# A change to a kernel

A Trainium2 kernel in raw Bass. Each change is traced through the code before it is run; then its result is given, and at the end why.

## The inputs

The reference program's inputs, by name, type and shape:

~~~text
x: float32 [8, 512, 512]
ctx_1024: float32 [8, 512, 512]
mask_1x1xSxS2_ik0: int32 [1, 1, 512, 512]
L0_xattn_wq: float32 [512, 512]
L0_xattn_wk: float32 [512, 64]
L0_xattn_wv: float32 [512, 64]
L0_xattn_wo: float32 [512, 512]
L0_ffn_Wr: float32 [512, 8]
L0_ffn_Wg: float32 [8, 512, 256]
L0_ffn_Wu: float32 [8, 512, 256]
L0_ffn_Wd: float32 [8, 256, 512]
L0_ffn_Sg: float32 [512, 512]
L0_ffn_Su: float32 [512, 512]
L0_ffn_Sd: float32 [512, 512]
L0_ffn_expert_bias: float32 [8]
~~~

## The kernel

This version passes the check below. Parts that the changes do not touch are left out, as marked.

~~~python
# ... lines 1 to 4 stand in the diff
import concourse.bass as bass
from concourse import mybir
F32, F32R, I32, U32 = mybir.dt.float32, mybir.dt.float32r, mybir.dt.int32, mybir.dt.uint32
ALU = mybir.AluOpType
ACT = mybir.ActivationFunctionType
P = 128
B, L, D = 8, 512, 512
TOKENS = B * L
TILES = TOKENS // P
TT = L // P
DC = D // P
# ... lines 16 to 21 left out
E, F, FS = 8, 256, 512
FC = F // P
CW = 2 * F + D // FC
VISITS = (TOKENS * 2 + E * (P - 1)) // P
BLOCK = TT * P
BLOCKS = TOKENS // BLOCK
W_SLOTS, X_SLOTS, Y_SLOTS, XN_SLOTS = 4, 8, 3, 4
PAIRS_AHEAD, GATHERS = 4, 4
COLUMNS = 6
SLOTS = E * TOKENS + (VISITS + 1) * P
# ... lines 32 to 37 left out
def tables(nc):
# ... lines 39 to 47 left out
    selector = np.zeros((DC, 32, E), np.float32)
    selector[:, 0:E] = np.eye(E)
    def constant(name, array):
        return nc.inline_tensor(array.astype(np.float32), name=name).ap()
    return dict(
# ... lines 53 to 56 left out
        columns=constant("c_columns", np.concatenate([np.arange(P)[:, None], np.tile(np.arange(E), (P, 1))], 1)),
        selector=constant("c_selector", selector.reshape(P, E)),
# ... lines 59 to 61 left out
def attention_phase(nc, k, x_rows, ctx_rows, mask, wq, wk, wv, wo, x2_rows):
    with ExitStack() as ctx:
# ... lines 64 to 69 left out
        half = sb("half", [P, 1])
# ... lines 71 to 73 left out
        wq_hi, wq_lo = sb("wq_hi", [P, DC, D], F32R), sb("wq_lo", [P, DC, D], F32R)
        wo_hi, wo_lo = sb("wo_hi", [P, DC, D], F32R), sb("wo_lo", [P, DC, D], F32R)
        wkv = sb("wkv", [P, DC, 2 * KV])
        x_in, ctx_in, x_res = sb("x_in", [P, 2, D]), sb("ctx_in", [P, 2, D]), sb("x_res", [P, 2, D])
# ... lines 78 to 101 left out
        names = "const_in kv_in wq_in wo_in mask_in wq_rounded wo_rounded weights_split consts_ready half_ready bias_ready ctx_used "
# ... lines 103 to 108 left out
        s = {n: ctx.enter_context(nc.semaphore("a_" + n)) for n in names.split()}
        x_loaded, ctx_loaded, res_loaded, stored = (
            [ctx.enter_context(nc.semaphore(f"a_{n}{i}")) for i in range(2)] for n in ("x_in", "ctx_in", "x_res", "stored"))
        STATS, XN, XT, Q, KT, WO = ({slot: t for t, slot in enumerate(slots)} for slots in (
# ... lines 113 to 123 left out
        def weigh_steps(part, h):
            g = h // GH - 1
            if g == -1:
                return [(g, c) for c in range(TT)] if h == 0 and part != "first" else [None] * TT
            return {0: [None, (g, 0), None, (g, 1)], 1: [None, (g, 2), None, (g, 3)]}.get(h % GH, [None] * TT)
        def scale_slot(part, h):
            if h == 1 and part != "first":
                return -1
            return h // GH - 1 if h % GH == 2 and h > GH else None
        def turns(first, last):
            order = []
            for h in range(H):
                if h % GH == 0 and not (first and h == 0):
# ... lines 137 to 139 left out
                if h % GH == 1 and not (first and h == 1):
                    order.append(("spread", h // GH - 1))
                if h in WO and not first:
# ... lines 143 to 157 left out
        orders = {"start": start, "first": turns(True, False), "middle": turns(False, False), "last": turns(False, True),
                  "end": [("inverse", -1), ("spread", -1)] + [("wo", t) for t in range(TT)]}
        before = {"first": "start", "middle": "middle", "last": "middle", "end": "last"}
        assert len(orders["middle"]) % 2 == 0 and orders["first"][-2:] == orders["middle"][-2:]
        bank_of_first = {"middle": 0, "last": 0, "first": len(orders["first"]) % 2, "end": len(orders["last"]) % 2}
        bank_of_first["start"] = (bank_of_first["first"] + len(start)) % 2
        def bank(part, kind, i):
            return psum[:, 6 + (bank_of_first[part] + orders[part].index((kind, i))) % 2, :]
        KINDS = {"xT": (TT, 1, "xT_split"), "ctxT": (TT, 1, "ctxT_ready"), "q": (TT, 1, "q_rotated"), "kv": (TT, 1, "kv_read"),
                 "kT": (TT, 1, "kT_ready"), "qT": (H, 0, "qT_ready"), "inverse": (HG, 0, "inverseT_ready"),
                 "spread": (HG, 0, "spread_ready"), "wo": (TT, -1, "x2_ready")}
        def upto(b, kind, i):
            per, ahead, _ = KINDS[kind]
            return b * per + (ahead * per + i + 1)
# ... lines 172 to 174 left out
        def bodies(eng, body):
            body("start", -1, 1)
            body("first", 0, 0)
# ... lines 178 to 182 left out
        with nc.Block() as block:
            @block.sync
            def _(sp):
                for i in range(2):
                    sp.sem_inc(stored[i], 16)
                def load_tile(b, t):
                    wait_count(sp, s["xn_ready"], b * TT + (TT + t - 1))
                    sp.dma_start(x_in[:, t % 2], x_rows[b * TT + (TT + t)]).then_inc(x_loaded[t % 2], 16)
# ... lines 191 to 194 left out
                def store(b, t):
                    sp.wait_ge(s["x2_ready"], b * TT + (t - TT + 1))
                    sp.dma_start(x2_rows[b * TT + (t - TT)], x2[:, t % 2]).then_inc(stored[t % 2], 16)
                def body(part, b, par):
                    if part == "start":
                        for dst, src in ((ident, k["ident"]), (pick_raw, k["pick"]), (rope_q, k["rope_q"]), (rope_k, k["rope_k"])):
                            sp.dma_start(dst[:], src).then_inc(s["const_in"], 16)
# ... lines 202 to 229 left out
            def _(pool):
                def inverse_root(b, t):
                    pool.wait_ge(s["moments_ready"], upto(b, "xT", t))
                    nc.gpsimd.tensor_tensor(rstd[:], moments[:, 1:2], half[:], ALU.pow).then_inc(s["rstd_ready"], 1)
# ... lines 234 to 264 left out
                def body(part, b, par):
                    if part == "start":
                        nc.gpsimd.memset(half[:], -0.5).then_inc(s["half_ready"], 1)
                        pool.wait_ge(s["half_ready"], 1)
# ... lines 269 to 373 left out
            def _(pe):
                pe.wait_ge(s["consts_ready"], 2)
# ... lines 376 to 473 left out
                def body(part, b, par):
# ... lines 475 to 503 left out
                    for h in range(H):
# ... lines 505 to 524 left out
                        if h % GH == 1 and not (part == "first" and h == 1):
# ... lines 526 to 542 left out
            def _(dve):
                def moments_of(b, t):
                    n = upto(b, "xT", t)
                    dve.wait_ge(x_loaded[t % 2], b * 32 + (48 + 16 * (t // 2)))
                    nc.vector.bn_stats(stats[:], x_in[:, t % 2]).then_inc(s["stats_ready"], 1)
                    dve.wait_ge(s["stats_ready"], n)
                    alone(dve, s["passed"])
                    wait_count(dve, s["xn_ready"], n - 1)
                    alone(dve, s["passed"])
                    nc.vector.bn_aggr(moments[:], stats[:]).then_inc(s["aggregated"], 1)
                    dve.wait_ge(s["aggregated"], n)
                    nc.vector.tensor_scalar(moments[:, 1:2], moments[:, 1:2], EPS, None, ALU.add).then_inc(s["moments_ready"], 1)
                def normalise(b, t):
                    n = upto(b, "xT", t)
                    dve.wait_ge(s["rstd_ready"], n)
                    wait_count(dve, s["xT_rounded"], n - 1)
                    nc.vector.tensor_scalar(xn[:], x_in[:, t % 2], moments[:, 0:1], rstd[:, 0:1], ALU.subtract, ALU.mult).then_inc(s["xn_ready"], 1)
                def x_low(part, b, t):
                    dve.wait_ge(s["xT_rounded"], upto(b, "xT", t))
                    nc.vector.tensor_tensor(xT_lo[:, t % 2], bank(part, "xT", t), xT_hi[:, t % 2].bitcast(F32), ALU.subtract).then_inc(s["xT_split"], 1)
                def rotate(src, table, t, heads, cos_part, sin_part):
                    halves = src.rearrange("p (h r d) -> p h r d", h=heads, r=2)
                    cos = table[:, t, 0].unsqueeze(1).broadcast_to([P, heads, DK])
                    sin = table[:, t, 1].rearrange("p (r d) -> p r d", r=2)
                    nc.vector.tensor_tensor(cos_part[:].rearrange("p (h d) -> p h d", h=heads), src.rearrange("p (h d) -> p h d", h=heads), cos, ALU.mult)
                    out = sin_part[:].rearrange("p (h r d) -> p h r d", h=heads, r=2)
                    nc.vector.tensor_tensor(out[:, :, 0], halves[:, :, 1], sin[:, 0].unsqueeze(1).broadcast_to([P, heads, DK // 2]), ALU.mult)
                    return nc.vector.tensor_tensor(out[:, :, 1], halves[:, :, 0], sin[:, 1].unsqueeze(1).broadcast_to([P, heads, DK // 2]), ALU.mult)
# ... lines 571 to 616 left out
                def body(part, b, par):
                    if part == "start":
                        dve.wait_ge(s["const_in"], 64)
                        nc.vector.tensor_copy(ident_r[:], ident[:]).then_inc(s["consts_ready"], 1)
                        nc.vector.tensor_copy(pick[:], pick_raw[:]).then_inc(s["consts_ready"], 1)
                        moments_of(b, 0)
                        normalise(b, 0)
                        dve.wait_ge(s["wq_rounded"], 1)
                        nc.vector.tensor_tensor(wq_lo[:], probs[:, 0], wq_hi[:].bitcast(F32), ALU.subtract).then_inc(s["weights_split"], 1)
                        x_low(part, b, 0)
                        moments_of(b, 1)
                        normalise(b, 1)
                        for t in range(TT):
# ... lines 630 to 636 left out
                            if t + 1 < TT:
                                x_low(part, b, t + 1)
                            turned_k(part, b, par, t)
                            if t + 2 < TT:
                                moments_of(b, t + 2)
                                normalise(b, t + 2)
# ... lines 643 to 653 left out
                    for h in range(H):
                        if h - 1 in WO and part != "first":
# ... lines 656 to 660 left out
                        if h in XT and part != "last":
                            x_low(part, b, XT[h])
# ... lines 663 to 677 left out
                        if h in XN and part != "last":
                            normalise(b, XN[h])
                        if h in STATS and part != "last":
                            moments_of(b, STATS[h])
                bodies(dve, body)
def ffn_phase(nc, k, x2_rows, xn_rows, out_rows, xn_all, out_all, wr, sg, su, sd, expert_bias, wg, wu, wd, pairs, halves, tile_table):
    with ExitStack() as ctx:
# ... lines 685 to 691 left out
        def sem(name):
            return ctx.enter_context(nc.semaphore("b_" + name))
        base = where[0]
        SLOT, MATRIX = 2 * DC * CW * 4, DC * D * 4
        w = put("w", [P, W_SLOTS, 2, DC, CW], F32R)
        raw = put("raw", [P, 3, DC, D], at=base)
        (sg_hi, sg_lo), (su_hi, su_lo), (sd_hi, sd_lo) = (
            [put(f"{n}_{part}", [P, DC, D], F32R, at=base + SLOT + MATRIX * (2 * i + q)) for q, part in enumerate(("hi", "lo"))]
            for i, n in enumerate(("sg", "su", "sd")))
        slot3 = base + 3 * SLOT
        act_half, hidden = put("act_half", [P, 2, BLOCK], at=slot3), put("hidden", [P, 2, BLOCK], at=slot3 + 8 * BLOCK)
        hT_hi, hT_lo = (put(f"hT_{part}", [P, FS // P, BLOCK], F32R, at=slot3 + 16 * BLOCK + MATRIX * q) for q, part in enumerate(("hi", "lo")))
        turned = where[0]
        xT = put("xT", [P, DC, BLOCK])
        xT_half = put("xT_half", [P, 2, 2, DC, BLOCK], F32R)
# ... lines 707 to 710 left out
        x_in, xn, rows = put("x_in", [P, 2 * TT, D]), put("xn", [P, XN_SLOTS, D]), put("rows", [P, X_SLOTS, D])
# ... lines 712 to 717 left out
        columns, selector, router_bias = put("columns", [P, 1 + E]), put("selector", [P, E]), put("router_bias", [P, E])
        router_raw, router = put("router_raw", [P, DC, E]), put("router", [P, DC, 32])
        stats, moments, rstd = put("stats", [P, 6]), put("moments", [P, 2, 2]), put("rstd", [P, 2])
        half = put("half", [P, 1])
        logits, best, best_at, best_f = put("logits", [P, TT, E]), put("best", [P, TT, E]), put("best_at", [P, TT, E], U32), put("best_f", [P, TT, 2])
        chosen, picked, prefix = put("chosen", [P, 2, TT, E]), put("picked", [P, TT, E]), put("prefix", [P, TT + 1, E])
        junk, place, slot_f = put("junk", [P, 2, TT, E]), put("place", [P, 2, TT]), put("slot_f", [P, TT, 2])
        gap, e_gap, gate_sum, gates = put("gap", [P, TT]), put("e_gap", [P, TT]), put("gate_sum", [P, TT]), put("gates", [P, TT, 2])
        token, slot, pair = put("token", [P, TT]), put("slot", [P, 2, TT, 2], I32), put("pair", [P, 2, TT, 2, 2], I32)
        counts_i, n_tiles, ends = put("counts_i", [P, 2, E], I32), put("n_tiles", [P, 2, E]), put("ends", [P, 2, 2, E])
        before, table_f, table = put("before", [P, 2, E]), put("table_f", [P, COLUMNS]), put("table", [P, COLUMNS], I32)
        psum = ctx.enter_context(nc.psum_tensor("b_psum", [P, 8, 512], F32))
# ... lines 730 to 743 stand in the diff
        PER_EXPERT = 2 * 16
        stacked = halves.rearrange("(e c) i p n -> e i p c n", c=DC)
# ... lines 746 to 757 stand in the diff
                def store_out(j, t):
                    sp.wait_ge(s["acc_ready"], TT * j + t + 1)
                    sp.dma_start(out_rows[TT * j + t], x_in[:, TT * (j % 2) + t]).then_inc(acc_stored[t], 16)
                wd_quarters = wd.rearrange("e f d -> e (f d)").rearrange("e (p c d) -> e c p d", p=P, c=DC)
                def load_piece(n):
                    i = n % 2
                    sp.dma_start(w_raw[:, i, 0:F], wg.rearrange("e (c p) f -> (e c) p f", p=P)[n]).then_inc(w_loaded[i], 16)
                    sp.dma_start(w_raw[:, i, F:2 * F], wu.rearrange("e (c p) f -> (e c) p f", p=P)[n]).then_inc(w_loaded[i], 16)
                    sp.dma_start(w_raw[:, i, 2 * F:CW], wd_quarters[n // DC, n % DC]).then_inc(w_loaded[i], 16)
                def store_piece(n):
                    sp.wait_ge(s["w_ready"], n + 1)
                    sp.dma_start(halves[n, 0], w_hi[:, n % 2].bitcast(F32)).then_inc(w_stored[n % 2], 16)
                    sp.dma_start(halves[n, 1], w_lo[:, n % 2].bitcast(F32)).then_inc(w_stored[n % 2], 16)
                    if n + 2 < E * DC:
                        load_piece(n + 2)
# ... lines 773 to 804 stand in the diff
                    row = sp.value_load(entry(n, 1), min_val=0, max_val=SLOTS - P)
                    sp.dma_start(pairs_sb[:, n:n + 1], pairs[bass.ds(row, P)].unsqueeze(1)).then_inc(pair_in[n % PAIRS_AHEAD], 16)
                def load_weights(r):
                    expert = sp.value_load(entry(r, 5), min_val=0, max_val=E - 1)
# ... lines 809 to 815 left out
                for i in range(2):
                    sp.wait_ge(w_stored[i], 32 * E * DC // 2)
                sp.wait_ge(s["split"], 2)
                sp.wait_ge(s["sd_split"], 1)
# ... lines 820 to 826 left out
                for i in range(2):
                    sp.wait_ge(scattered[i], 16 * 2 * TT * BLOCKS // 2)
# ... lines 829 to 831 left out
                for t in range(TT):
                    store_out(BLOCKS - 1, t)
# ... lines 834 to 842 left out
                for r in range(W_SLOTS, E):
# ... lines 844 to 846 left out
            def _(pool):
                def inverse_root(n):
                    pool.wait_ge(s["moments_ready"], n + 1)
                    nc.gpsimd.tensor_tensor(rstd[:, n % 2:n % 2 + 1], moments[:, n % 2, 1:2], half[:], ALU.pow).then_inc(s["rstd_ready"], 1)
                def split_piece(n):
                    pool.wait_ge(w_loaded[n % 2], 48 * (n // 2 + 1))
                    if n >= 2:
                        pool.wait_ge(w_stored[n % 2], 32 * (n // 2))
                    nc.gpsimd.tensor_copy(w_hi[:, n % 2], w_raw[:, n % 2]).then_inc(s["pool_step"], 1)
                    pool.wait_ge(s["pool_step"], n + 1)
                    nc.gpsimd.tensor_tensor(w_lo[:, n % 2], w_raw[:, n % 2], w_hi[:, n % 2].bitcast(F32), ALU.subtract).then_inc(s["w_ready"], 1)
                def scatter(j, t):
                    if t == 0:
                        pool.wait_ge(s["pair_ready"], j + 1)
                    if j == 0 and t == 0:
                        pool.wait_ge(s["slots_clear"], 16)
                    alone(pool, s["passed"])
# ... lines 864 to 872 stand in the diff
                nc.gpsimd.memset(unused[:, :, 1], 0).then_inc(s["clear_ready"], 1)
                inverse_root(2)
                inverse_root(3)
# ... lines 876 to 893 stand in the diff
                        for t in range(1, TT):
                            inverse_root(TT + t)
                        for t in range(TT):
                            scatter(0, t)
                        for n in pieces:
# ... lines 899 to 905 stand in the diff
                def fetch(n):
                    pool.wait_ge(pair_in[n % PAIRS_AHEAD], 16 * (n // PAIRS_AHEAD) + 16)
                    if n >= GATHERS:
                        pool.wait_ge(rows_in[n % GATHERS], 16 * (n // GATHERS))
# ... lines 910 to 912 left out
                    pool.indirect_dma_start(out=rows[:, n % X_SLOTS], out_offset=None, in_=xn_all, in_offset=bass.IndirectOffsetOnAxis(ap=pairs_sb[:, n, 0:1], axis=0),
                                            bounds_check=TOKENS - 1, oob_is_err=False).then_inc(rows_in[n % GATHERS], 16)
                def give(n):
# ... lines 916 to 918 left out
                    if n == 0:
                        for t in range(TT):
                            pool.wait_ge(acc_stored[t], 16 * BLOCKS)
# ... lines 922 to 932 left out
                    if n + X_SLOTS < VISITS:
                        fetch(n + X_SLOTS)
                    give(n)
                for i in range(2):
# ... lines 937 to 943 stand in the diff
                    nc.scalar.activation(hi[:], raw[:, i], ACT.Copy).then_inc(s["rounded"], 1)
                def x_copy(n):
                    j, t = n // TT, n % TT
                    act.wait_ge(s["xT_filled"], n + 1)
                    if t == 0 and j > 0:
                        act.wait_ge(s["part_filled"], j)
                        act.wait_ge(s["xT_split"], TT * j)
                    nc.scalar.activation(xT[:, :, P * t:P * (t + 1)], psum[:, XT + n % 2].rearrange("p (c k) -> p c k", c=DC), ACT.Copy).then_inc(s["xT_copied"], 1)
                def x_high(n):
                    j, t = n // TT, n % TT
                    act.wait_ge(s["xT_copied"], n + 1)
                    if t == 0 and j >= 2:
                        act.wait_ge(s["up_filled"], TT * (j - 1))
                    nc.scalar.activation(xT_half[:, j % 2, 0, :, P * t:P * (t + 1)], xT[:, :, P * t:P * (t + 1)], ACT.Copy).then_inc(s["xT_rounded"], 1)
# ... lines 958 to 970 left out
                    act.wait_ge(s["part_filled"], j + 1)
                    if j > 0:
                        act.wait_ge(s["logits_filled"], j)
                    nc.scalar.activation(part_sb[:], psum[:, VOTES], ACT.Copy).then_inc(s["part_copied"], 1)
# ... lines 975 to 985 stand in the diff
                x_copy(3)
                x_high(3)
                copy_part(0)
                round_weights(sd_hi, 2)
                for j in range(BLOCKS):
                    for f in range(TT):
# ... lines 992 to 998 stand in the diff
                            copy_part(j + 1)
                        h_high(j, f)
                    if j + 1 < BLOCKS:
                        route(j + 1)
# ... lines 1003 to 1033 left out
            def _(pe):
                def x_transposes(n):
                    pe.wait_ge(s["xn_ready"], n + 1)
                    if n >= 2:
                        pe.wait_ge(s["xT_copied"], n - 1)
                    for c in range(DC):
                        last = nc.tensor.transpose(psum[:, XT + n % 2, P * c:P * (c + 1)], xn[:, n % XN_SLOTS, P * c:P * (c + 1)], ident[:])
                    last.then_inc(s["xT_filled"], 1)
# ... lines 1042 to 1045 left out
                def across(j, f, out, hi, lo):
                    for c in range(DC):
                        mm = three(out, hi[:, c, P * f:P * (f + 1)], lo[:, c, P * f:P * (f + 1)], xT_half[:, j % 2, 0, c], xT_half[:, j % 2, 1, c], c == 0, c == DC - 1)
# ... lines 1049 to 1070 left out
                def votes(j):
# ... lines 1072 to 1074 left out
                    for c in range(DC):
                        mm = nc.tensor.matmul(psum[32 * c:32 * (c + 1), VOTES], router[:, c], xT[:, c], start=True, stop=True)
                    mm.then_inc(s["part_filled"], 1)
                def collect(j):
                    pe.wait_ge(s["part_copied"], j + 1)
                    for t in range(TT):
                        mm = nc.tensor.matmul(psum[:, SMALL, E * t:E * (t + 1)], part_sb[:, P * t:P * (t + 1)], selector[:], start=True, stop=True)
                    mm.then_inc(s["logits_filled"], 1)
                def rank(j):
# ... lines 1084 to 1088 left out
                    if j == BLOCKS - 1:
                        mm = nc.tensor.matmul(psum[:, SMALL, COUNTS], ones[:], prefix[:, TT], start=True, stop=True)
                    mm.then_inc(s["rank_filled"], 1)
                def v_x_transposes(n):
# ... lines 1093 to 1097 left out
                    for c in range(DC):
                        last = nc.tensor.transpose(psum[:, XT + n % 2, P * c:P * (c + 1)], rows[:, n % X_SLOTS, P * c:P * (c + 1)], ident[:])
# ... lines 1100 to 1102 left out
                def weights_of(n):
                    pe.wait_ge(s["v_w_there"], pe.value_load(entry(n, 0), min_val=1, max_val=E))
                def half_of(at, i, c, first, last):
                    return w[:, bass.ds(at, 1), i, c, first:last]
                def gate_up(n, at):
# ... lines 1108 to 1113 left out
                    for c in range(DC):
                        mm = three(psum[:, GATE_UP + n % 2], vT_hi[:, n % 2, P * c:P * (c + 1)], vT_lo[:, n % 2, P * c:P * (c + 1)],
                                   half_of(at, 0, c, 0, 2 * F), half_of(at, 1, c, 0, 2 * F), c == 0, c == DC - 1)
# ... lines 1117 to 1135 left out
                pe.wait_ge(s["ident_in"], 16)
                for t in range(TT):
                    x_transposes(t)
                pe.wait_ge(s["consts_ready"], 1)
                votes(0)
                pe.wait_ge(s["split"], 1)
                for j in range(BLOCKS):
# ... lines 1143 to 1157 stand in the diff
                    if j == 0:
                        pe.wait_ge(s["sd_split"], 1)
                    for t in range(TT):
                        down(j, t)
                        if t == 0 and j + 1 < BLOCKS:
                            collect(j + 1)
                        if j == BLOCKS - 1 and t in (1, 2):
                            v_x_transposes(t - 1)
                    if j + 1 < BLOCKS:
# ... lines 1167 to 1184 left out
            @block.vector
            def _(dve):
                count = [0]
                def then(ins):
                    count[0] += 1
# ... lines 1190 to 1196 stand in the diff
                def normalise(n):
                    dve.wait_ge(s["rstd_ready"], n + 1)
                    if n >= XN_SLOTS:
                        dve.wait_ge(xn_stored[n % XN_SLOTS], 16 * (n // XN_SLOTS))
                        dve.wait_ge(s["xT_filled"], n - XN_SLOTS + 1)
                    nc.vector.tensor_scalar(xn[:, n % XN_SLOTS], x_in[:, n % (2 * TT)], moments[:, n % 2, 0:1], rstd[:, n % 2:n % 2 + 1],
                                            ALU.subtract, ALU.mult).then_inc(s["xn_ready"], 1)
                def x_low(n):
                    j, t = n // TT, n % TT
                    dve.wait_ge(s["xT_rounded"], n + 1)
                    nc.vector.tensor_tensor(xT_half[:, j % 2, 1, :, P * t:P * (t + 1)], xT[:, :, P * t:P * (t + 1)],
                                            xT_half[:, j % 2, 0, :, P * t:P * (t + 1)].bitcast(F32), ALU.subtract).then_inc(s["xT_split"], 1)
                def split_weights(lo, hi, i):
                    dve.wait_ge(s["rounded"], i + 1)
                    nc.vector.tensor_tensor(lo[:], raw[:, i], hi[:].bitcast(F32), ALU.subtract).then_inc(s["split"], 1)
# ... lines 1212 to 1226 left out
                def add(j, t):
                    n = TT * j + t
                    x = x_in[:, TT * (j % 2) + t]
# ... lines 1230 to 1233 left out
                def choose(j):
                    dve.wait_ge(s["logits_filled"], j + 1)
                    then(nc.vector.tensor_tensor(logits[:], by_expert(psum[:, SMALL, LOGITS]), router_bias[:].unsqueeze(1).broadcast_to([P, TT, E]), ALU.add))
# ... lines 1237 to 1244 left out
                    numbers = columns[:, 1:1 + E].unsqueeze(1).broadcast_to([P, TT, E])
                    nc.vector.tensor_tensor(chosen[:, 0], numbers, best_f[:, :, 0:1].broadcast_to([P, TT, E]), ALU.is_equal)
                    then(nc.vector.tensor_tensor(chosen[:, 1], numbers, best_f[:, :, 1:2].broadcast_to([P, TT, E]), ALU.is_equal))
# ... lines 1248 to 1252 left out
                def assign(j):
# ... lines 1254 to 1265 left out
                    nc.vector.tensor_copy(pair[:, j % 2, :, :, 0], token[:].unsqueeze(2).broadcast_to([P, TT, 2]))
                    then(nc.vector.tensor_copy(pair[:, j % 2, :, :, 1].bitcast(F32), gates[:]))
                    nc.vector.tensor_scalar(token[:], token[:], float(BLOCK), None, ALU.add).then_inc(s["pair_ready"], 1)
                def tiles_of_experts():
# ... lines 1270 to 1274 left out
                    then(nc.vector.memset(n_tiles[:, 1, 0:E:E - 1], 1.0))
                    then(nc.vector.tensor_copy(ends[:, 0], n_tiles[:]))
                    for src, shift in enumerate((1, 2, 4)):
                        src %= 2
                        then(nc.vector.tensor_copy(ends[:, 1 - src, :, 0:shift], ends[:, src, :, 0:shift]))
                        then(nc.vector.tensor_tensor(ends[:, 1 - src, :, shift:E], ends[:, src, :, shift:E], ends[:, src, :, 0:E - shift], ALU.add))
                def visits_of_experts():
                    then(nc.vector.tensor_scalar(before[:, 0], ends[:, 1, 0], columns[:, 0:1], None, ALU.is_le))
                    then(nc.vector.tensor_tensor_reduce(before[:, 1, 0:E - 1], before[:, 0, 0:E - 1], n_tiles[:, 0, 0:E - 1], 1.0, 0.0, ALU.mult, ALU.add, table_f[:, 4:5]))
                    then(nc.vector.tensor_tensor_reduce(before[:, 1, 0:E - 1], before[:, 0, 0:E - 1], n_tiles[:, 1, 0:E - 1], 1.0, 0.0, ALU.mult, ALU.add, table_f[:, 2:3]))
                    then(nc.vector.tensor_reduce(table_f[:, 0:1], before[:, 0, 0:E - 1], mybir.AxisListType.X, ALU.add))
                    then(nc.vector.tensor_tensor(table_f[:, 1:2], columns[:, 0:1], table_f[:, 4:5], ALU.subtract))
                    then(nc.vector.tensor_scalar(table_f[:, 1:2], table_f[:, 1:2], float(P), None, ALU.mult))
                    then(nc.vector.scalar_tensor_tensor(table_f[:, 1:2], table_f[:, 0:1], float(TOKENS), table_f[:, 1:2], ALU.mult, ALU.add))
                    then(nc.vector.tensor_scalar(table_f[:, 0:1], table_f[:, 2:3], 1.0, None, ALU.add))
                    then(nc.vector.scalar_tensor_tensor(table_f[:, 4:5], columns[:, 0:1], -1.0, table_f[:, 4:5], ALU.add, ALU.max))
                def ring_of_experts():
                    then(nc.vector.tensor_scalar(before[:, 0], ends[:, 1, 1], columns[:, 0:1], None, ALU.is_le))
                    then(nc.vector.tensor_scalar(n_tiles[:, 0, E - 1:E], ends[:, 1, 0, E - 2:E - 1], -1.0, float(VISITS), ALU.mult, ALU.add))
                    then(nc.vector.tensor_reduce(table_f[:, 5:6], before[:, 0], mybir.AxisListType.X, ALU.add))
                    then(nc.vector.tensor_scalar(table_f[:, 5:6], table_f[:, 5:6], float(E - 1), None, ALU.min))
# ... lines 1296 to 1315 left out
                moments_of(0)
                moments_of(1)
                normalise(0)
                moments_of(2)
                normalise(1)
                x_low(0)
                moments_of(3)
                normalise(2)
                x_low(1)
# ... lines 1325 to 1337 stand in the diff
                for j in range(BLOCKS):
# ... lines 1339 to 1365 stand in the diff
                        if t == 0 and ahead:
                            choose(j + 1)
                        if not ahead and t in (1, 2):
                            v_x_low(t - 1)
# ... lines 1370 to 1374 left out
def build(nc, x, ctx, mask, wq, wk, wv, wo, wr, wg, wu, wd, sg, su, sd, expert_bias, out):
    def scratch(name, shape, dt=F32):
        return nc.dram_tensor(name, shape, dt, kind="Internal").ap()
    def tiles(rows):
        return rows.rearrange("(t p) d -> t p d", p=P)
    x2, xn = scratch("x2_rows", (TOKENS, D)), scratch("xn_rows", (TOKENS, D))
    halves = scratch("w_halves", (E * DC, 2, P, CW))
# ... lines 1382 to 1385 left out
    ffn_phase(nc, k, tiles(x2), tiles(xn), tiles(out_rows), xn, out_rows, wr, sg, su, sd, expert_bias, wg, wu, wd, pairs, halves, tile_table)
_INS = ["x", "ctx_1024", "mask_1x1xSxS2_ik0"] + [f"L0_xattn_{n}" for n in ("wq", "wk", "wv", "wo")]
_INS += [f"L0_ffn_{n}" for n in ("Wr", "Wg", "Wu", "Wd", "Sg", "Su", "Sd", "expert_bias")]
def kernel(**inputs):
    import numpy as _np
    import concourse.bacc as _bacc
    from concourse import mybir as _mybir
    from concourse.bass_utils import run_bass_kernel_spmd as _run
# ... lines 1394 to 1402 left out
~~~

## The check

Each version is built for the chip and then run in the instruction-level simulator with its race detector on. The run must end, and the outputs must be finite and agree with the reference within bounds. A version can fail by a data race, a semaphore race, a deadlock, NaN or inf, wrong values, a read of memory that it has not written, or a refusal by the build. The simulator fills memory that was never written with NaN and refuses most reads of bytes that still belong to an earlier tile.

## Change 1, to the kernel above

~~~diff
--- before.py
+++ after.py
@@ -1,4 +1,3 @@
-import itertools
 import math
 from contextlib import ExitStack
 import numpy as np
@@ -730,14 +729,15 @@
         XT, GATE, UP, DOWN, VOTES, SMALL = 0, 2, 3, 4, 6, 7
         GATE_UP, HT = 2, 6
         LOGITS, RANK, COUNTS = slice(0, TT * E), slice(64, 64 + TT * E), slice(96, 96 + E)
-        names = "const_in ident_in wr_in bias_in raw_in0 raw_in1 raw_in2 rounded split sd_split consts_ready half_ready router_clear cleared clear_ready slots_clear "
+        names = "const_in ident_in raw_in0 raw_in1 raw_in2 rounded split sd_split consts_ready constants_set clear_ready slots_clear "
         names += "moments_ready rstd_ready xn_ready xT_filled xT_copied xT_rounded xT_split gate_filled squashed gated up_filled hid_ready h_rounded h_split down_filled acc_ready "
         names += "part_filled part_copied logits_filled gap_ready e_gap_ready picked_ready rank_filled pair_ready vec_step pool_step passed "
         names += "w_ready table_ready table_out table_in "
         names += "v_w_in v_w_there v_xT_filled v_xT_rounded v_xT_split v_gate_filled v_squashed v_gated v_hidden_ready v_hT_filled v_hT_rounded "
         names += "v_hT_split v_down_filled v_y_ready"
         s = {n: sem(n) for n in names.split()}
-        x_loaded, acc_stored, xn_stored = ([sem(f"{n}{i}") for i in range(TT)] for n in ("x_in", "acc_stored", "xn_stored"))
+        x_loaded = [sem(f"x_in{i}") for i in range(2 * TT)]
+        acc_stored, xn_stored = ([sem(f"{n}{i}") for i in range(TT)] for n in ("acc_stored", "xn_stored"))
         scattered, added, w_loaded, w_stored = ([sem(f"{n}{i}") for i in range(2)] for n in ("scattered", "added", "w_in", "w_stored"))
         rows_in = [sem(f"rows_in{i}") for i in range(GATHERS)]
         pair_in = [sem(f"pair_in{i}") for i in range(PAIRS_AHEAD)]
@@ -746,12 +746,12 @@
         def entry(n, column):
             return table_row[0:1, COLUMNS * n + column:COLUMNS * n + column + 1]
         def pieces_of(j):
-            return range(min(5 * j, E * DC), min(5 * j + 5, E * DC))
+            return range(max(5 * j - 2, 0), min(5 * j + 3, E * DC))
         with nc.Block() as block:
             @block.sync
             def _(sp):
                 def load_x(j, t):
-                    sp.dma_start(x_in[:, TT * (j % 2) + t], x2_rows[TT * j + t]).then_inc(x_loaded[t], 16)
+                    sp.dma_start(x_in[:, TT * (j % 2) + t], x2_rows[TT * j + t]).then_inc(x_loaded[TT * (j % 2) + t], 16)
                 def store_xn(n):
                     sp.wait_ge(s["xn_ready"], n + 1)
                     sp.dma_start(xn_rows[n], xn[:, n % XN_SLOTS]).then_inc(xn_stored[n % XN_SLOTS], 16)
@@ -773,32 +773,34 @@
                 for t in range(TT):
                     load_x(0, t)
                 sp.dma_start(ident[:], k["ident"]).then_inc(s["ident_in"], 16)
-                sp.dma_start(router_raw[:], wr.rearrange("(c p) n -> p c n", p=P)).then_inc(s["wr_in"], 16)
+                sp.dma_start(router_raw[:], wr.rearrange("(c p) n -> p c n", p=P)).then_inc(s["const_in"], 16)
                 for dst, src in ((tri, k["tri"]), (ones, k["ones"]), (columns, k["columns"]), (selector, k["selector"])):
                     sp.dma_start(dst[:], src).then_inc(s["const_in"], 16)
-                sp.dma_start(router_bias[:], expert_bias.rearrange("(a e) -> a e", a=1).broadcast_to([P, E])).then_inc(s["bias_in"], 16)
+                sp.dma_start(router_bias[:], expert_bias.rearrange("(a e) -> a e", a=1).broadcast_to([P, E])).then_inc(s["const_in"], 16)
+                load_piece(0)
+                load_piece(1)
+                for t in range(TT):
+                    load_x(1, t)
                 for t in range(TT):
                     store_xn(t)
                 sp.wait_ge(s["clear_ready"], 2)
                 sp.dma_start(pairs.rearrange("(p s) w -> p s w", p=P), unused[:]).then_inc(s["slots_clear"], 16)
-                load_piece(0)
-                load_piece(1)
-                pieces = iter(range(E * DC))
                 for j in range(BLOCKS - 1):
-                    for t in range(TT):
-                        if j > 0:
+                    if j > 0:
+                        for t in range(TT):
                             sp.wait_ge(acc_stored[t], 16 * j)
-                        load_x(j + 1, t)
+                            load_x(j + 1, t)
                     for t in range(TT):
                         store_xn(TT * (j + 1) + t)
-                        if t != 2 and (j > 0 or t == 3):
-                            for n in itertools.islice(pieces, 1):
-                                store_piece(n)
+                        if j > 0 and t != 2:
+                            store_piece(5 * j - 3 + min(t, 2))
                     for t in range(TT):
-                        if t < 2:
-                            for n in itertools.islice(pieces, 1):
-                                store_piece(n)
+                        if j > 0 and t < 2:
+                            store_piece(5 * j + t)
                         store_out(j, t)
+                    if j == 0:
+                        store_piece(0)
+                        store_piece(1)
                 def load_pairs(n):
                     if n >= PAIRS_AHEAD:
                         sp.wait_ge(pair_in[n % PAIRS_AHEAD], 16 * (n // PAIRS_AHEAD))
@@ -864,9 +866,9 @@
                     for i in range(2):
                         pool.indirect_dma_start(out=pairs, out_offset=bass.IndirectOffsetOnAxis(ap=slot[:, j % 2, t, i:i + 1], axis=0),
                                                 in_=pair[:, j % 2, t, i], in_offset=None).then_inc(scattered[j % 2], 16)
-                nc.gpsimd.memset(half[:], -0.5).then_inc(s["half_ready"], 1)
-                nc.gpsimd.memset(router[:], 0.0).then_inc(s["router_clear"], 1)
-                pool.wait_ge(s["half_ready"], 1)
+                nc.gpsimd.memset(half[:], -0.5).then_inc(s["constants_set"], 1)
+                nc.gpsimd.memset(router[:], 0.0).then_inc(s["constants_set"], 1)
+                pool.wait_ge(s["constants_set"], 1)
                 inverse_root(0)
                 nc.gpsimd.memset(unused[:, :, 0], NO_TOKEN).then_inc(s["clear_ready"], 1)
                 inverse_root(1)
@@ -876,18 +878,19 @@
                 pool.wait_ge(s["rounded"], 3)
                 nc.gpsimd.tensor_tensor(sd_lo[:], raw[:, 2], sd_hi[:].bitcast(F32), ALU.subtract).then_inc(s["sd_split"], 1)
                 inverse_root(TT)
-                nc.gpsimd.memset(rows[:], 0.0).then_inc(s["cleared"], 1)
+                nc.gpsimd.memset(rows[:], 0.0).then_inc(s["constants_set"], 1)
                 for j in range(BLOCKS - 1):
                     pieces = list(pieces_of(j))
                     if j > 0:
                         inverse_root(TT * (j + 1))
-                        for t in range(TT):
-                            scatter(j, t)
-                            if t % 2 == 1:
-                                inverse_root(TT * (j + 1) + t // 2 + 1)
-                        for n in pieces[0:1]:
-                            split_piece(n)
+                        scatter(j, 0)
+                        inverse_root(TT * (j + 1) + 1)
+                        split_piece(pieces[0])
+                        inverse_root(TT * (j + 1) + 2)
+                        scatter(j, 1)
                         inverse_root(TT * (j + 1) + 3)
+                        scatter(j, 2)
+                        scatter(j, 3)
                         for n in pieces[1:]:
                             split_piece(n)
                     else:
@@ -899,7 +902,7 @@
                             split_piece(n)
                 for t in range(TT):
                     scatter(BLOCKS - 1, t)
-                pool.wait_ge(s["cleared"], 1)
+                pool.wait_ge(s["constants_set"], 3)
                 pool.wait_ge(s["table_in"], 16)
                 for i in range(XN_SLOTS):
                     pool.wait_ge(xn_stored[i], 16 * TILES // XN_SLOTS)
@@ -937,7 +940,7 @@
                     pool.wait_ge(added[i], 16 * ((VISITS + 1 - i) // 2))
             @block.scalar
             def _(act):
-                for i, src in enumerate((sg, su, sd)):
+                def load_raw(src, i):
                     act.dma_start(raw[:, i], src.rearrange("(c p) n -> p c n", p=P)).then_inc(s[f"raw_in{i}"], 16)
                 def round_weights(hi, i):
                     act.wait_ge(s[f"raw_in{i}"], 16)
@@ -975,11 +978,14 @@
                 def route(j):
                     act.wait_ge(s["gap_ready"], j + 1)
                     nc.scalar.activation(e_gap[:], gap[:], ACT.Exp).then_inc(s["e_gap_ready"], 1)
+                load_raw(sg, 0)
                 x_copy(0)
+                load_raw(su, 1)
                 x_high(0)
+                x_copy(1)
+                load_raw(sd, 2)
+                x_high(1)
                 round_weights(sg_hi, 0)
-                x_copy(1)
-                x_high(1)
                 x_copy(2)
                 x_high(2)
                 round_weights(su_hi, 1)
@@ -992,7 +998,10 @@
                         squash(j, f)
                         if j == 0 and f == 0:
                             route(0)
-                        if j + 1 < BLOCKS:
+                        if f > 0 and j + 1 < BLOCKS:
+                            if f == 1:
+                                x_copy(TT * (j + 1))
+                                x_high(TT * (j + 1))
                             x_copy(TT * (j + 1) + f)
                             x_high(TT * (j + 1) + f)
                         if f == TT - 1 and j + 1 < BLOCKS:
@@ -1143,15 +1152,15 @@
                     for f in range(TT):
                         gate(j, f)
                         if j == 0 and f == 0:
-                            pe.wait_ge(s["const_in"], 64)
+                            pe.wait_ge(s["const_in"], 96)
                             collect(0)
                             pe.wait_ge(s["split"], 2)
                         if j == 0 and f == 1:
                             rank(0)
-                        if f == TT - 1 and j + 1 < BLOCKS:
-                            x_transposes(TT * (j + 1) + f)
+                        if f in (1, TT - 1) and j + 1 < BLOCKS:
+                            x_transposes(TT * (j + 1) + f // 2 * 3)
                         up(j, f)
-                        if f < TT - 1 and j + 1 < BLOCKS:
+                        if f in (1, 2) and j + 1 < BLOCKS:
                             x_transposes(TT * (j + 1) + f)
                     if j + 1 < BLOCKS:
                         votes(j + 1)
@@ -1190,7 +1199,7 @@
                     ins.then_inc(s["vec_step"], 1)
                     dve.wait_ge(s["vec_step"], count[0])
                 def moments_of(n):
-                    dve.wait_ge(x_loaded[n % TT], 16 * (n // TT + 1))
+                    dve.wait_ge(x_loaded[n % (2 * TT)], 16 * (n // (2 * TT) + 1))
                     then(nc.vector.bn_stats(stats[:], x_in[:, n % (2 * TT)]))
                     then(nc.vector.bn_aggr(moments[:, n % 2], stats[:]))
                     nc.vector.tensor_scalar(moments[:, n % 2, 1:2], moments[:, n % 2, 1:2], EPS, None, ALU.add).then_inc(s["moments_ready"], 1)
@@ -1325,13 +1334,11 @@
                 normalise(3)
                 split_weights(sg_lo, sg_hi, 0)
                 x_low(2)
-                dve.wait_ge(s["router_clear"], 1)
-                dve.wait_ge(s["wr_in"], 16)
+                dve.wait_ge(s["constants_set"], 2)
+                dve.wait_ge(s["const_in"], 96)
                 nc.vector.tensor_copy(router[:, :, 0:E], router_raw[:]).then_inc(s["consts_ready"], 1)
                 x_low(3)
                 split_weights(su_lo, su_hi, 1)
-                dve.wait_ge(s["const_in"], 64)
-                dve.wait_ge(s["bias_in"], 16)
                 nc.vector.memset(prefix[:], 0.0)
                 for t in range(TT):
                     nc.vector.tensor_scalar(token[:, t:t + 1], columns[:, 0:1], float(P * t), None, ALU.add)
@@ -1339,27 +1346,33 @@
                     ahead = j + 1 < BLOCKS
                     if j > 0:
                         assign(j)
-                    if ahead:
-                        moments_of(TT * (j + 1))
+                    first = TT * (j + 1)
                     for f in range(TT):
-                        if f > 0 and ahead:
-                            x_low(TT * (j + 1) + f - 1)
-                        if f > 0 and ahead:
-                            normalise(TT * (j + 1) + f)
                         gated(j, f)
                         if j == 0 and f == 0:
                             choose(0)
-                        if f == 0 and ahead:
-                            normalise(TT * (j + 1))
-                        if f + 1 < TT and ahead:
-                            moments_of(TT * (j + 1) + f + 1)
-                        if not ahead and f < 3:
-                            (tiles_of_experts, visits_of_experts, ring_of_experts)[f]()
+                        if ahead and f == 0:
+                            moments_of(first)
+                        if ahead and f in (1, 2):
+                            x_low(first + f - 1)
+                            normalise(first + f)
+                        if ahead and f == 2:
+                            moments_of(first + 3)
+                        if ahead and f == 3:
+                            x_low(first + 2)
+                        if not ahead and f < 2:
+                            (tiles_of_experts, ring_of_experts)[f]()
                         make_hidden(j, f)
                         if j == 0 and f == 1:
                             assign(0)
-                        if f == TT - 1 and ahead:
-                            x_low(TT * (j + 1) + f)
+                        if ahead and f in (0, 2):
+                            normalise(first + f // 2 * 3)
+                        if ahead and f < 2:
+                            moments_of(first + f + 1)
+                        if ahead and f == 3:
+                            x_low(first + 3)
+                        if not ahead and f == 0:
+                            visits_of_experts()
                         h_low(j, f)
                     for t in range(TT):
                         add(j, t)
~~~

### Trace

1. The diff, hunk by hunk.
   - `import itertools` goes.
   - Semaphores: `wr_in`, `bias_in`, `half_ready`, `router_clear`, `cleared` go; `constants_set` comes; `x_loaded` grows from 4 to 8.
   - `pieces_of(j)` shifts by two; `load_x` increments `x_loaded[TT * (j % 2) + t]`.
   - SP: six DMAs share `const_in`; `load_piece(0)`, `load_piece(1)` and `load_x(1, t)` move up; `store_piece` gets explicit numbers.
   - Pool: memsets of `half`, `router`, `rows` increment `constants_set`; scatters and splits are interleaved anew.
   - ACT: `load_raw` is spread out; x copies skip f=0 and double at f=1.
   - PE: waits `const_in` at 96; transposes move to f=1,1,2,3.
   - DVE: new `x_loaded` index, merged waits, reordered block body.

2. Names. Semaphores: minus 5, plus 1, plus 4, so the total is unchanged. Printed uses of `itertools` were the two `islice` calls, both removed. Lines left out cannot be judged here.

3. `const_in`: can a partial count release a reader? The increments are `router_raw`, `tri`, `ones`, `columns`, `selector`, `router_bias`: 6 × 16 = 96. Both printed waits in this phase ask for 96. The Trainium skill's DMA page warns that an intermediate value of a shared semaphore does not say which transfer landed; 96 is the full sum, which closes it.

4. `constants_set`: `half` gives 1, `router` 2, `rows` 3, all from Pool. Could `wait_ge(s["constants_set"], 1)` be met by the `router` memset first? The GPSIMD page has each core take instruction N+1 only after its share of N, and an instruction completes when all eight cores are done, so completion of `router` implies completion of `half`. DVE waits 2 before copying into `router`; Pool waits 3 before fetching into `rows`. Each count names one state.

5. `x_loaded`. With n = TT*j + t, n % 8 = 4*(j%2) + t, matching the increment. n=0 waits 16 on sem 0, n=4 waits 16 on sem 4, n=8 waits 32 on sem 0, n=31 waits 64 on sem 7. `load_x(1, t)` now flies beside `load_x(0, t)`, but on other semaphores and in `x_in` slots 4..7. For j>0, `load_x(j + 1, t)` overwrites the slot of block j-1 after `acc_stored[t]` reaches 16*j, which is exactly the stores of blocks 0..j-1.

6. Early `load_piece`. Could `w_raw` share bytes with something still live? Its placement is left out. It was formerly started beside the DMA reading `unused`, with no completion wait, so the move adds overlap only with the opening work; nothing printed shows an alias.

7. Piece numbering. `pieces_of`: j=0 gives 0..2, j=1 gives 3..7, j=2 gives 8..12, j=6 gives 28..31. All 32 are covered and `pieces[0]` always exists. SP stores 0,1 at the end of j=0; j=1 stores 2,3,4 in the first loop and 5,6 in the second; j=6 stores 27..31. Each semaphore `w_stored[i]` gets 16 pieces × 32, as the final wait asks.

8. Does the split/store chain deadlock? `split_piece(n)` needs `store_piece(n - 2)` finished, which needs `w_ready` n-1.
   - j=0: split(2) needs store_piece(0), behind `store_out(0, 3)`. That needs DVE's `add(0, 3)`; Pool has already issued inverse roots 4..7 and the scatters of block 0.
   - j=1: split(3), between roots 9 and 10, needs store_piece(1), also at the end of SP's j=0. DVE wants root 10 only in block 1, after all of block 0's adds.
   - Middle j: split(5j-2) needs store_piece(5j-4), in SP block j-1's second loop, behind `store_out(j-1, 0)`; block j-1 adds precede it. Split(5j-1), 5j and 5j+1 need stores 5j-3, 5j-2 and 5j-1, behind `store_xn` of the four new tiles, whose roots Pool has already issued. Split(5j+2) needs store 5j.
   - j=6 ends at split(31), which needs store 29 = 5·6-1.
   No cycle.

9. Raw buffer reuse: `load_piece(n + 2)` follows `w_ready` n+1, the subtraction that reads `w_raw` last. `w_hi` and `w_lo` are guarded by `w_stored` before the copy. Nothing moved inside `split_piece`.

10. Scatters: t=0 first, then 1,2,3, so the `pair_ready` wait still precedes all four. `assign(j)` opens DVE's block j, before `moments_of(first)`, so Pool's preceding inverse root is no obstacle. The lines of `assign` that guard reuse of `pair` are left out. A wait there on block j-2 would already be served, because its scatters precede Pool's later work.

11. Transposes and copies, block 0. PE: gate0, up0, gate1, rank, xT4, up1, xT5, gate2, up2, xT6, gate3, xT7, up3; `f // 2 * 3` is 0 at f=1 and 3 at f=3. ACT copies 4,5 at f=1, 6 at f=2, 7 at f=3, in the same order.
   - DVE: normalise 4 and moments 5 at f=0; x_low 4, normalise 5, moments 6 at f=1; x_low 5, normalise 6, moments 7, normalise 7 at f=2; x_low 6 and 7 at f=3.
   - At f=1 ACT waits for xT5 before `h_high`. xT5 needs normalise 5, which needs x_low 4, which needs ACT's x_high 4, already issued.
   - xT7 sits before up3 and needs normalise 7, which follows make_hidden for f=2, fed by up2. No ring.

12. PSUM. Tile n uses bank n % 2; `x_transposes(n)` waits `xT_copied` n-1, which is the copy of n-2. For xT6 that is the copy of 4. So PE and ACT never hold one XT bank together. `xT` itself: the t=0 copy still waits `part_filled` and `xT_split`.

13. `moments` and `rstd` have two slots. moments 6 overwrites slot 0 after normalise 4; moments 7 overwrites slot 1 after normalise 5; moments 8 comes in the next block after normalise 6. Inverse_root(n) waits `moments_ready` n+1, which follows normalise(n-2) on strictly FIFO DVE. Slots hold.

14. `xn`: normalise(4) waits `xn_stored[0]` 16 and `xT_filled` 1. SP's earlier items before `store_xn` are loads without unmet waits. Later normalises ask for the previous block only.

15. ACT opening: the raw load for each index is issued before its `round_weights`, each on its own `raw_in` semaphore. DVE reaches normalise 3 without `rounded`, and x_low(1) needs x_high(1), now issued before rounding `sg_hi`. Pool's `rounded` 3 still follows `copy_part(0)`, which needs votes(0) and so `const_in` 96.

16. Last block: tiles at f=0, visits after make_hidden at f=0, ring at f=1. `n_tiles[:, 0, E - 1:E]` is rewritten only in ring, after visits. `then` numbers follow issue order.

17. Weighing. Nothing traced fails. The riskiest new access is the early `load_x(1, t)` sharing time with block 0, closed by `x_loaded[n % (2 * TT)]`. The riskiest order is Pool's `split_piece(pieces[0])` between inverse roots, closed by SP's block j-1 stores. Residual doubt lies in left-out waits. The forecast is a pass.

Verdict before the run: it passes the check (chance of passing: 86 in 100).

### Result

The version passed the check.

## Why change 1 passed

A near version failed with a semaphore race:

~~~text
SemaphoreRace: SP (I-8913) increments semaphore 226:b_x_in0 from 16 to 32 and is not ordered after DVE (I-25036)'s wait for it >= 16, which can be met by SP (I-8896) (incremented it to 16) and also by this update: on hardware the wait may pass after either.
~~~

From that version to this one (the hunks that bear on the fault; 8 others are left out):

~~~diff
--- before.py
+++ after.py
@@ -738,5 +737,6 @@
         names += "v_hT_split v_down_filled v_y_ready"
         s = {n: sem(n) for n in names.split()}
-        x_loaded, acc_stored, xn_stored = ([sem(f"{n}{i}") for i in range(TT)] for n in ("x_in", "acc_stored", "xn_stored"))
+        x_loaded = [sem(f"x_in{i}") for i in range(2 * TT)]
+        acc_stored, xn_stored = ([sem(f"{n}{i}") for i in range(TT)] for n in ("acc_stored", "xn_stored"))
         scattered, added, w_loaded, w_stored = ([sem(f"{n}{i}") for i in range(2)] for n in ("scattered", "added", "w_in", "w_stored"))
         rows_in = [sem(f"rows_in{i}") for i in range(GATHERS)]
@@ -752,5 +752,5 @@
             def _(sp):
                 def load_x(j, t):
-                    sp.dma_start(x_in[:, TT * (j % 2) + t], x2_rows[TT * j + t]).then_inc(x_loaded[t], 16)
+                    sp.dma_start(x_in[:, TT * (j % 2) + t], x2_rows[TT * j + t]).then_inc(x_loaded[TT * (j % 2) + t], 16)
                 def store_xn(n):
                     sp.wait_ge(s["xn_ready"], n + 1)
@@ -1200,5 +1200,5 @@
                     dve.wait_ge(s["vec_step"], count[0])
                 def moments_of(n):
-                    dve.wait_ge(x_loaded[n % TT], 16 * (n // TT + 1))
+                    dve.wait_ge(x_loaded[n % (2 * TT)], 16 * (n // (2 * TT) + 1))
                     then(nc.vector.bn_stats(stats[:], x_in[:, n % (2 * TT)]))
                     then(nc.vector.bn_aggr(moments[:, n % 2], stats[:]))
~~~

The change most easily breaks at `load_x(1, t)`, which now starts beside `load_x(0, t)`. Before the change these loads came after SP's `store_xn(t)`, whose wait on `xn_ready` follows DVE's waits for tiles 0 to 3. That protection went with the move.

The near version had the move, but both loads incremented `x_loaded[t]`. On `b_x_in0` the message names SP I-8896, which raises it to 16, and I-8913, which raises it from 16 to 32. Nothing orders I-8913's increment after that of I-8896 or after DVE's I-25036, which waits for 16 and is likely `moments_of(0)`. The message states the rule: the wait may pass after either update. The Trainium skill's DMA page gives the hardware reason: with two transfers in flight on one semaphore, early increments of the second can fill the count before the first has landed.

Here `x_loaded[TT * (j % 2) + t]` and the matching `n % (2 * TT)` give tiles 0 and 4 separate semaphores. Semaphore 0 is next incremented by `load_x(2, 0)`. SP issues that after `sp.wait_ge(acc_stored[t], 16 * j)` with j = 1, so after the output store of tile 0 and hence after DVE's wait. The other semaphores repeat this every second block. A run on a chip: not run.

The trace in hindsight. The forecast was right. Step 5 decided it: "on other semaphores and in `x_in` slots 4..7", with waits of 16, 16, 32 and 64 for n = 0, 4, 8, 31, which recount correctly. The 96 of `const_in` is six increments of 16; pieces run 0..2, 3..7, up to 28..31; each `w_stored` ends at 512.

Step 6 rested on the unprinted placement of `w_raw`, step 10 on unprinted lines of `assign`, and step 16's "rewritten only in ring" partly on unprinted lines of `tiles_of_experts`. The pass settles these for the simulator, along with the Pool and SP piece order of step 8.

To carry over. When a change issues a DMA earlier, past a wait that had ordered it after the consumer of the previous transfer on its semaphore, check that the two transfers in flight have separate semaphores, or a wait that counts both, and that each reuse follows the old wait or the increments it counted.
